# A change to a kernel

A Trainium2 kernel in Tile for eight cores. Each change is traced through the code before it is run; then its result is given, and at the end why.

## The reference

~~~python
import numpy as np
import jax
import jax.numpy as jnp
def _softmax(x, axis=-1):
    return jax.nn.softmax(x, axis=axis)
def _gelu(x):
    return jax.nn.gelu(x, approximate=True)
def _silu(x):
    return jax.nn.silu(x)
def _sigmoid(x):
    return jax.nn.sigmoid(x)
def _layernorm(x, axis=-1, eps=1e-05):
    m = jnp.mean(x, axis=axis, keepdims=True)
    v = jnp.var(x, axis=axis, keepdims=True)
    return (x - m) / jnp.sqrt(v + eps)
def _scatter_add(tgt, idx, src, axis=0):
    return tgt.at[idx].add(src)
def _segment_sum(src, seg, n):
    return jax.ops.segment_sum(src, seg, n)
kernel_name = 'mk_adaln_d1_jaxref_r8_ed8d82'
def setup_float32(seed: int=0):
    np.random.seed(seed)
    _w = jnp.asarray
    def _L0_attn_setup():
        import math
        import jax, jax.numpy as jnp
        import numpy as np
        B, T, E, H = (2, 256, 256, 16)
        D = E // H
        def _alibi_slopes(n):
            start = 2.0 ** (-2.0 ** (-(math.log2(n) - 3)))
            return np.array([start * start ** i for i in range(n)], dtype=np.float32)
        key = jax.random.key(0)
        ks = jax.random.split(key, 5)
        w_scale = 0.02
        return {'x': jax.random.normal(ks[0], (B, T, E), dtype=jnp.float32), 'Wq': jax.random.normal(ks[1], (E, E), dtype=jnp.float32) * w_scale, 'bq': jnp.zeros((E,), jnp.float32), 'Wk': jax.random.normal(ks[2], (E, E), dtype=jnp.float32) * w_scale, 'bk': jnp.zeros((E,), jnp.float32), 'Wv': jax.random.normal(ks[3], (E, E), dtype=jnp.float32) * w_scale, 'bv': jnp.zeros((E,), jnp.float32), 'Wo': jax.random.normal(ks[4], (E, E), dtype=jnp.float32) * w_scale, 'bo': jnp.zeros((E,), jnp.float32), 'slopes': jnp.asarray(_alibi_slopes(H))}
    _L0_attn_in = _L0_attn_setup()
    def _L0_ffn_setup():
        import jax, jax.numpy as jnp
        import numpy as np
        TOP_K = 4
        NUM_EXPERTS = 16
        key = jax.random.key(0)
        ks = jax.random.split(key, 6)
        B, S, H, I, E = (2, 128, 256, 224, NUM_EXPERTS)
        return {'x': jax.random.normal(ks[0], (B, S, H), dtype=jnp.float32), 'router_w': jax.random.normal(ks[1], (E, H), dtype=jnp.float32) * 0.02, 'expert_bias': jnp.zeros((E,), dtype=jnp.float32), 'gate_proj': jax.random.normal(ks[2], (E, H, I), dtype=jnp.float32) * 0.02, 'up_proj': jax.random.normal(ks[3], (E, H, I), dtype=jnp.float32) * 0.02, 'down_proj': jax.random.normal(ks[4], (E, I, H), dtype=jnp.float32) * 0.02}
    _L0_ffn_in = _L0_ffn_setup()
    _L0_c = _w((lambda *s: np.random.randn(*s).astype(np.float32) * 0.05)(1, 256))
    _L0_wmod = _w((lambda *s: np.random.randn(*s).astype(np.float32) * 0.05)(256, 6 * 256) * 256 ** (-0.5))
    _d = {'L0_attn_x': _L0_attn_in['x'], 'L0_attn_Wq': _L0_attn_in['Wq'], 'L0_attn_bq': _L0_attn_in['bq'], 'L0_attn_Wk': _L0_attn_in['Wk'], 'L0_attn_bk': _L0_attn_in['bk'], 'L0_attn_Wv': _L0_attn_in['Wv'], 'L0_attn_bv': _L0_attn_in['bv'], 'L0_attn_Wo': _L0_attn_in['Wo'], 'L0_attn_bo': _L0_attn_in['bo'], 'L0_attn_slopes': _L0_attn_in['slopes'], 'L0_ffn_router_w': _L0_ffn_in['router_w'], 'L0_ffn_expert_bias': _L0_ffn_in['expert_bias'], 'L0_ffn_gate_proj': _L0_ffn_in['gate_proj'], 'L0_ffn_up_proj': _L0_ffn_in['up_proj'], 'L0_ffn_down_proj': _L0_ffn_in['down_proj'], 'L0_c': _L0_c, 'L0_wmod': _L0_wmod}
    _x0 = _d['L0_attn_x']
    _d['L0_attn_x'] = jax.random.normal(jax.random.fold_in(jax.random.key(0), 1), (1, 1024, 256), dtype=_x0.dtype)
    del _x0
    return _d
def reference_float32(L0_attn_x, L0_attn_Wq, L0_attn_bq, L0_attn_Wk, L0_attn_bk, L0_attn_Wv, L0_attn_bv, L0_attn_Wo, L0_attn_bo, L0_attn_slopes, L0_ffn_router_w, L0_ffn_expert_bias, L0_ffn_gate_proj, L0_ffn_up_proj, L0_ffn_down_proj, L0_c, L0_wmod):
    def _L0_attn_ref(x, Wq, bq, Wk, bk, Wv, bv, Wo, bo, slopes):
        import math
        import jax, jax.numpy as jnp
        import numpy as np
        B, T, E, H = (2, 256, 256, 16)
        D = E // H
        def _alibi_slopes(n):
            start = 2.0 ** (-2.0 ** (-(math.log2(n) - 3)))
            return np.array([start * start ** i for i in range(n)], dtype=np.float32)
        b, t, e = x.shape
        h, d = (H, e // H)
        scaling = d ** (-0.5)
        q = (jnp.einsum('bte,fe->btf', x, Wq) + bq) * scaling
        k = jnp.einsum('bte,fe->btf', x, Wk) + bk
        v = jnp.einsum('bte,fe->btf', x, Wv) + bv
        q = q.reshape(b, t, h, d)
        k = k.reshape(b, t, h, d)
        v = v.reshape(b, t, h, d)
        scores = jnp.einsum('bihd,bjhd->bhij', q, k)
        pos = jnp.arange(t)
        alibi = -jnp.abs(pos[None, :] - pos[:, None]).astype(scores.dtype)
        scores = scores + slopes[:, None, None] * alibi
        probs = jax.nn.softmax(scores.astype(jnp.float32), axis=-1).astype(scores.dtype)
        out = jnp.einsum('bhij,bjhd->bihd', probs, v).reshape(b, t, e)
        return jnp.einsum('bte,fe->btf', out, Wo) + bo
    def _L0_ffn_ref(x, router_w, expert_bias, gate_proj, up_proj, down_proj):
        import jax, jax.numpy as jnp
        import numpy as np
        TOP_K = 4
        NUM_EXPERTS = 16
        logits = jnp.einsum('bsh,eh->bse', x, router_w) + expert_bias
        scores = jax.nn.softmax(logits, axis=-1)
        top_w, top_idx = jax.lax.top_k(scores, TOP_K)
        top_w = top_w / jnp.sum(top_w, axis=-1, keepdims=True)
        g = jnp.einsum('bsh,khe->bske', x, gate_proj)
        u = jnp.einsum('bsh,khe->bske', x, up_proj)
        act = jax.nn.silu(g) * u
        out = jnp.einsum('bske,keh->bskh', act, down_proj)
        sel = jnp.take_along_axis(out, top_idx[..., None], axis=2)
        return jnp.sum(sel * top_w[..., None], axis=2)
    x = L0_attn_x
    mod = (_silu(L0_c) @ L0_wmod).reshape(L0_c.shape[0], 6, 1, -1)
    sa, ca, ga, sb, cb, gb = (mod[:, 0], mod[:, 1], mod[:, 2], mod[:, 3], mod[:, 4], mod[:, 5])
    ga = (2 * (ga >= 0) - 1) * jnp.maximum(jnp.abs(ga), 0.25)
    gb = (2 * (gb >= 0) - 1) * jnp.maximum(jnp.abs(gb), 0.25)
    h = _layernorm(x, axis=-1) * (1 + ca) + sa
    x = x + ga * _L0_attn_ref(h, L0_attn_Wq, L0_attn_bq, L0_attn_Wk, L0_attn_bk, L0_attn_Wv, L0_attn_bv, L0_attn_Wo, L0_attn_bo, L0_attn_slopes)
    h = _layernorm(x, axis=-1) * (1 + cb) + sb
    x = x + gb * _L0_ffn_ref(h, L0_ffn_router_w, L0_ffn_expert_bias, L0_ffn_gate_proj, L0_ffn_up_proj, L0_ffn_down_proj)
    return x
_drawn_inputs = setup_float32
def setup_float32(seed=0):
    import zlib
    import numpy as np
    out = dict(_drawn_inputs(seed))
    spreads = {'L0_attn_bq': (0.0, 0.8),
     'L0_attn_bk': (0.0, 0.8),
     'L0_attn_bv': (0.0, 0.8),
     'L0_attn_bo': (0.0, 0.331),
     'L0_ffn_expert_bias': (0.0, 0.8)}
    factors = {'L0_attn_Wq': 8.0,
     'L0_attn_Wk': 8.0,
     'L0_attn_Wv': 8.0,
     'L0_attn_Wo': 6.051,
     'L0_attn_slopes': 8.0,
     'L0_ffn_router_w': 8.0,
     'L0_ffn_gate_proj': 8.0,
     'L0_ffn_up_proj': 8.0,
     'L0_ffn_down_proj': 8.0}
    for name, (base, spread) in spreads.items():
        noise = np.random.default_rng([zlib.crc32(name.encode()), seed]).standard_normal(out[name].shape)
        drawn = base * np.exp(spread * noise) if base else spread * noise
        out[name] = jnp.asarray(drawn.astype(out[name].dtype))
    for name, factor in factors.items():
        out[name] = (out[name] * factor).astype(out[name].dtype)
    return out
def setup_inputs():
    return {k: jnp.asarray(v).astype(jnp.bfloat16) for k, v in setup_float32(0).items()}
def reference(**inputs):
    out = reference_float32(**{k: v.astype(jnp.float32) for k, v in inputs.items()})
    return jax.tree.map(lambda v: v.astype(jnp.bfloat16), out)
~~~

## The kernel

This version passes the check below.

~~~python
import contextlib
import numpy as np
import concourse.bass as bass
from concourse import mybir
from concourse.replica_groups import get_cc_xor_peer_info
BF = mybir.dt.bfloat16
F32 = mybir.dt.float32
HF = mybir.dt.float16
ACT = mybir.ActivationFunctionType
ALU = mybir.AluOpType
SHIFT = 50.0
Z_LO, Z_HI = 1e-30, 1e33
def input_shard_spec():
    return {}
def _tables():
    p = np.arange(128)
    ident = np.eye(128, dtype=np.float32)
    negabs = -np.abs(p[:, None] - p[None, :]).astype(np.float32)
    d = p % 32
    mq = np.zeros((128, 128), np.float32)
    mq[d < 16] = 1.0
    mq[d == 16] = -4.0 * np.arange(128)
    mq[(d == 17) | (d == 18)] = 4.0
    mq[d == 19] = -4.0 * SHIFT
    gm = np.zeros((128, 128), np.float32)
    cs = np.zeros((128, 4), np.float32)
    for h in range(16):
        gm[h, (h % 4) * 32:(h % 4) * 32 + 32] = 1.0
        cs[h, h // 4] = 1.0
    cst = np.concatenate([ident, gm, cs, negabs, mq], axis=1).astype(np.float16)
    mk = np.zeros((8, 128, 8, 128), np.float32)
    lo = np.arange(128, dtype=np.float32)
    for pid in range(8):
        for k in range(8):
            jb = (pid + k) % 8
            s = float(np.sign(pid - jb))
            mk[pid, d < 16, k, :] = 1.0
            mk[pid, d == 16, k, :] = s
            mk[pid, d == 17, k, :] = s * (jb - pid) * 128.0
            mk[pid, d == 18, k, :] = s * lo
            mk[pid, d == 19, k, :] = 1.0
    return cst, mk.reshape(8 * 128, 1024).astype(np.float16)
def kernel(tc, ins, outs):
    nc = tc.nc
    out = outs[0]
    V, S, G, T = nc.vector, nc.scalar, nc.gpsimd, nc.tensor
    x = ins["L0_attn_x"]
    cst_np, mk_np = _tables()
    cst_d = nc.inline_tensor(cst_np, name="cst_tab")
    mk_d = nc.inline_tensor(mk_np, name="mk_tab")
    es = contextlib.ExitStack()
    sb = es.enter_context(tc.sbuf_pool(name="sb", bufs=1))
    pp = es.enter_context(tc.psum_pool(name="pp", bufs=1))
    Sb = [pp.tile([128, 2, 512], F32, name=f"S{i}") for i in range(2)]
    Ob = [pp.tile([128, 512], F32, name=f"O{i}") for i in range(2)]
    Pj = [pp.tile([128, 512], F32, name=f"J{i}")[:] for i in range(2)]
    rot = {"j": 0, "s": 0, "p": 0}
    def nxt(key, lst):
        rot[key] += 1
        return lst[rot[key] % len(lst)]
    def st(shape, dt, name):
        return sb.tile(shape, dt, name=name)
    xt = [st([128, 256], BF, f"xt{k}") for k in range(8)]
    ccol = st([128, 2], BF, "ccol")
    wm = st([128, 2, 1536], BF, "wm")
    cst = st([128, 516], HF, "cst")
    mk = st([128, 1024], HF, "mk")
    wqn = st([128, 2, 256], BF, "wqn")
    wkn = st([128, 2, 256], BF, "wkn")
    wvn = st([128, 2, 256], BF, "wvn")
    won = st([128, 2, 256], BF, "won")
    gk = st([16, 2, 32], BF, "gk")
    slbc = st([128, 16], BF, "slbc")
    ebbc = st([128, 16], BF, "ebbc")
    bvb = st([128, 2], BF, "bvb")
    bvc = st([128, 2], F32, "bvc")
    boc = st([128, 2], BF, "boc")
    rwn = st([16, 256], BF, "rwn")
    wgu = st([128, 16, 2, 2, 224], BF, "wgu")
    wdn = st([128, 28, 256], BF, "wdn")
    junk = st([128, 512], HF, "junk")
    es.enter_context(tc.manual_schedule(engines={mybir.EngineType.PE, mybir.EngineType.Activation,
                                                 mybir.EngineType.DVE, mybir.EngineType.SP,
                                                 mybir.EngineType.Pool}))
    S.preload_act_table_set("natural_log_exp_and_others")
    V.memset(gk[:], 0.0)
    V.memset(gk[:, 0, 17:20], 1.0)
    V.memset(gk[:, 1, 16:20], 1.0)
    V.memset(junk[:], 0.0)
    WkT = st([128, 2, 16, 32], BF, "WkT")
    WqT = st([128, 2, 16, 32], BF, "WqT")
    QBD = st([128, 4, 4, 128], HF, "QBD")
    Va = st([128, 8, 16, 17], HF, "Va")
    eps = st([128, 1], F32, "eps")
    V.memset(eps[:], 1e-5)
    V.memset(WkT[:], 0.0)
    V.memset(WqT[:], 0.0)
    V.memset(QBD[:], 0.0)
    V.memset(Va[:, :, :, 16:17], 1.0)
    wm_d = ins["L0_wmod"][:, :].rearrange("(p k) f -> p k f", k=2)
    def wn(ap):
        return ap.rearrange("(m p) e -> p m e", p=128)
    nc.sync.dma_start(out=ccol[:], in_=ins["L0_c"][0, :].rearrange("(p k) -> p k", k=2))
    wm_d = ins["L0_wmod"][:, :].rearrange("(p k) f -> p k f", k=2)
    def wn(ap):
        return ap.rearrange("(m p) e -> p m e", p=128)
    nc.scalar.dma_start(out=cst[:], in_=cst_d[:, :])
    nc.scalar.dma_start(out=wkn[:], in_=wn(ins["L0_attn_Wk"][:, :]))
    nc.scalar.dma_start(out=wqn[:], in_=wn(ins["L0_attn_Wq"][:, :]))
    nc.scalar.dma_start(out=wvn[:], in_=wn(ins["L0_attn_Wv"][:, :]))
    pid_s = nc.sync.partition_id()
    def ldx(k):
        off = ((pid_s + k) % 8) * 128
        nc.sync.dma_start(out=xt[k][:], in_=x[0, bass.ds(off, 128), :])
    ldx(0)
    ldx(1)
    nc.sync.dma_start(out=wm[:, :, 0:512], in_=wm_d[:, :, 0:512])
    nc.sync.dma_start(out=mk[:], in_=mk_d[bass.ds(pid_s * 128, 128), :])
    for k in range(2, 8):
        ldx(k)
    nc.sync.dma_start(out=wm[:, :, 512:1536], in_=wm_d[:, :, 512:1536])
    nc.sync.dma_start(out=won[:], in_=wn(ins["L0_attn_Wo"][:, :]))
    nc.sync.dma_start(out=rwn[:], in_=ins["L0_ffn_router_w"][:, :])
    with nc.allow_non_contiguous_dma("small bias vectors"):
        sl = ins["L0_attn_slopes"][:]
        G.dma_start(out=gk[:, 0, 16:17], in_=sl.rearrange("(h o) -> h o", o=1))
        G.dma_start(out=gk[:, 0, 0:16], in_=ins["L0_attn_bk"][:].rearrange("(h d) -> h d", d=16))
        G.dma_start(out=gk[:, 1, 0:16], in_=ins["L0_attn_bq"][:].rearrange("(h d) -> h d", d=16))
        G.dma_start(out=slbc[:], in_=sl.partition_broadcast(128))
    gp, up, dp = ins["L0_ffn_gate_proj"], ins["L0_ffn_up_proj"], ins["L0_ffn_down_proj"]
    dpf = dp[:, :, :].rearrange("e i h -> (e i) h").rearrange("(c p) h -> p c h", p=128)
    for g in range(4):
        es4 = slice(4 * g, 4 * g + 4)
        nc.sync.dma_start(out=wgu[:, es4, 0], in_=gp[es4].rearrange("e (p k) i -> p e k i", k=2))
        nc.sync.dma_start(out=wgu[:, es4, 1], in_=up[es4].rearrange("e (p k) i -> p e k i", k=2))
        nc.sync.dma_start(out=wdn[:, 7 * g:7 * g + 7], in_=dpf[:, 7 * g:7 * g + 7])
    ident = cst[:, 0:128]
    gmk = cst[0:16, 128:256]
    csl = cst[0:16, 256:260]
    negabs = cst[:, 260:388]
    mq = cst[:, 388:516]
    def warm(n, cols=512, bank=None):
        for _ in range(n):
            T.matmul((Sb[0][:, 0] if bank is None else bank)[:, 0:cols], lhsT=junk[:, 0:128], rhs=junk[:, 0:cols], start=True, stop=True)
    identb_t = st([128, 128], BF, "identb")
    mv = st([128, 8, 2], F32, "mv")
    rstd = st([128, 8], F32, "rstd")
    xh = [st([128, 2, 256], HF, f"xh{c}") for c in range(4)]
    hT = [st([128, 2, 256], HF, f"hT{c}") for c in range(4)]
    KT = [st([128, 4, 256], HF, f"KT{c}") for c in range(4)]
    Mq4 = st([128, 4, 128], HF, "Mq4")
    bst = [st([128, 6], F32, f"bst{i}") for i in range(4)]
    def ln_stats(k):
        V.bn_stats(out=bst[k % 4][:], in_=xt[k][:])
        V.bn_aggr(out=mv[:, k], in_=bst[k % 4][:])
    def ln_rstd(a, b):
        S.activation(out=rstd[:, a:b], in_=mv[:, a:b, 1], func=ACT.Ln, bias=eps[:])
        S.activation(out=rstd[:, a:b], in_=rstd[:, a:b], func=ACT.Exp, scale=-0.5)
    def ln_norm(k, eng=None):
        (eng or V).tensor_scalar(out=xh[k // 2][:, k % 2], in0=xt[k][:], scalar1=mv[:, k, 0:1],
                        scalar2=rstd[:, k:k + 1], op0=ALU.subtract, op1=ALU.mult)
    ce = st([128, 2], F32, "ce")
    sc = st([128, 2], F32, "sc")
    shl = st([128, 2, 2], BF, "shl")
    mod = st([128, 12], F32, "mod")
    mhl = st([128, 12, 2], F32, "mhl")
    wmv = wm[:].rearrange("p k (s u) -> p k s u", u=256)
    def modpart(lo, hi):
        mp = nxt("j", Pj)[:, 0:24].rearrange("p (a b) -> p a b", b=2)
        for ch in range(lo, hi):
            s, h = ch // 2, ch % 2
            for k in range(2):
                if s in (3, 4):
                    lw = wmv[:, k, s].rearrange("p (q two) -> p two q", two=2)[:, h]
                else:
                    lw = wmv[:, k, s, h * 128:(h + 1) * 128]
                T.matmul(mp[:, ch, :], lhsT=lw, rhs=shl[:, k, :], start=(ch == lo and k == 0),
                         stop=(ch == hi - 1 and k == 1), skip_group_check=True)
        V.tensor_copy(out=mhl[:, lo:hi], in_=mp[:, lo:hi])
        V.tensor_tensor(out=mod[:, lo:hi], in0=mhl[:, lo:hi, 0], in1=mhl[:, lo:hi, 1], op=ALU.add)
    def wtrans(src, dt=BF, bank=None):
        ps = (nxt("j", Pj) if bank is None else bank).bitcast(dt)[:, 0:512].rearrange("p (k m f) -> p k m f", k=2, m=2)
        for kk in range(2):
            for m in range(2):
                T.transpose(ps[:, kk, m, :], src[:, m, kk * 128:(kk + 1) * 128],
                            identb_t[:] if dt == BF else ident)
        return ps
    def padview(ps):
        return ps.rearrange("p k m (h d) -> p k (m h) d", d=16)
    gl = st([16, 2, 4, 32], HF, "gl")
    acol = st([128, 2, 4], F32, "acol")
    def fr_trans(c, split=False):
        ps = nxt("j", Pj).bitcast(HF)[:, 0:512].rearrange("p (k t) -> p k t", k=2)
        for kk in range(2):
            for b in range(2):
                T.transpose(ps[:, kk, b * 128:(b + 1) * 128], xh[c][:, b, kk * 128:(kk + 1) * 128], ident)
        for kk in range(2):
            if split and kk == 1:
                S.activation(out=hT[c][:, kk], in_=ps[:, kk], func=ACT.Identity, bias=mod[:, kk:kk + 1],
                             scale=mod[:, 2 + kk:3 + kk])
            else:
                V.tensor_scalar(out=hT[c][:, kk], in0=ps[:, kk], scalar1=mod[:, 2 + kk:3 + kk],
                                scalar2=mod[:, kk:kk + 1], op0=ALU.mult, op1=ALU.add)
    WkTf = WkT[:].rearrange("p k h d -> p k (h d)")
    WqTf = WqT[:].rearrange("p k h d -> p k (h d)")
    WvT = st([128, 2, 256], BF, "WvT")
    def fr_k_mm(c, half):
        ps = nxt("j", Pj).rearrange("p (a t) -> p a t", a=2)
        for c2 in range(2):
            cc = 2 * half + c2
            for kk in range(2):
                T.matmul(ps[:, c2], lhsT=WkTf[:, kk, cc * 128:(cc + 1) * 128], rhs=hT[c][:, kk],
                         start=(kk == 0), stop=(kk == 1))
        return ps
    def fr_k_ev(c, half, ps):
        for c2 in range(2):
            cc = 2 * half + c2
            V.scalar_tensor_tensor(out=KT[c][:, cc], in0=mk[:, c * 256:(c + 1) * 256],
                                   scalar=acol[:, 0, cc:cc + 1], in1=ps[:, c2], op0=ALU.mult, op1=ALU.add)
    def fr_k(c, half):
        fr_k_ev(c, half, fr_k_mm(c, half))
    qps = Ob[0][:].rearrange("p (a t) -> p a t", a=4)
    def fr_q_mm(half):
        for cc in range(2 * half, 2 * half + 2):
            T.matmul(qps[:, cc], lhsT=ident, rhs=Mq4[:, cc], start=True, stop=False)
            for kk in range(2):
                T.matmul(qps[:, cc], lhsT=WqTf[:, kk, cc * 128:(cc + 1) * 128], rhs=hT[0][:, kk, 0:128],
                         start=False, stop=(kk == 1))
    def fr_q_ev(half, r, eng):
        h2_ = slice(2 * half, 2 * half + 2)
        rs = slice(32 * r, 32 * r + 32)
        if eng is V:
            V.tensor_scalar(out=QBD[rs, h2_, r], in0=qps[rs, h2_], scalar1=0.25, scalar2=None, op0=ALU.mult)
        else:
            S.activation(out=QBD[rs, h2_, r], in_=qps[rs, h2_], func=ACT.Copy, scale=0.25)
    def fr_v(c):
        ps = nxt("j", Pj).rearrange("p (a t) -> p a t", a=2)
        for b in range(2):
            for kk in range(2):
                T.matmul(ps[:, b], lhsT=hT[c][:, kk, b * 128:(b + 1) * 128], rhs=WvT[:, kk],
                         start=(kk == 0), stop=(kk == 1))
        dst, src = Va[:, 2 * c:2 * c + 2, :, 0:16], ps.rearrange("p b (h d) -> p b h d", d=16)
        if c == 0:
            S.activation(out=dst, in_=src, func=ACT.Copy)
        else:
            V.tensor_copy(out=dst, in_=src)
    slI = st([128, 4, 4, 128], HF, "slI")
    slv = slbc[:].rearrange("p (c r) -> p c r", r=4)
    for c in range(4):
        G.tensor_tensor(out=slI[:, c], in0=ident.unsqueeze(1).broadcast_to([128, 4, 128]),
                        in1=slv[:, c].unsqueeze(2).broadcast_to([128, 4, 128]), op=ALU.mult)
    with nc.allow_non_contiguous_dma("small bias vectors"):
        G.dma_start(out=bvb[:], in_=ins["L0_attn_bv"][:].rearrange("(k p) -> p k", p=128))
        G.dma_start(out=boc[:], in_=ins["L0_attn_bo"][:].rearrange("(k p) -> p k", p=128))
        G.dma_start(out=ebbc[:], in_=ins["L0_ffn_expert_bias"][:].partition_broadcast(128))
    land = st([128, 8, 256], BF, "land")
    warm(5)
    V.tensor_copy(out=identb_t[:], in_=ident)
    S.activation(out=ce[:], in_=ccol[:], func=ACT.Exp, scale=-1.0)
    psk = wtrans(wkn)
    S.activation(out=WkT[:, :, :, 0:16], in_=padview(psk), func=ACT.Copy)
    V.tensor_scalar(out=ce[:], in0=ce[:], scalar1=1.0, scalar2=None, op0=ALU.add)
    V.reciprocal(out=ce[:], in_=ce[:])
    V.tensor_tensor(out=sc[:], in0=ce[:], in1=ccol[:], op=ALU.mult)
    V.tensor_copy(out=shl[:, :, 0], in_=sc[:])
    V.tensor_tensor(out=shl[:, :, 1], in0=sc[:], in1=shl[:, :, 0], op=ALU.subtract)
    V.tensor_copy(out=gk[:, 1, 17:19], in_=gk[:, 0, 16:17].broadcast_to([16, 2]))
    for q in range(2):
        V.tensor_tensor(out=gl[:, q], in0=gk[:, q].unsqueeze(1).broadcast_to([16, 4, 32]),
                        in1=gmk.rearrange("p (r d) -> p r d", d=32), op=ALU.mult)
    warm(1)
    psq = wtrans(wqn, bank=Sb[1][:, 0])
    S.activation(out=WqT[:, :, :, 0:16], in_=padview(psq), func=ACT.Copy)
    psv = wtrans(wvn, bank=Ob[1][:])
    S.activation(out=WvT[:].rearrange("p k f -> p (k f)"), in_=psv.rearrange("p k m f -> p (k m f)"),
                 func=ACT.Copy)
    aps = nxt("j", Pj)[:, 0:8].rearrange("p (q c) -> p q c", q=2)
    for q in range(2):
        T.matmul(aps[:, q], lhsT=gl[:, q].rearrange("p r d -> p (r d)"), rhs=csl, start=(q == 0),
                 stop=(q == 1), skip_group_check=True)
    ln_stats(0)
    V.tensor_copy(out=acol[:], in_=aps)
    ln_stats(1)
    ln_rstd(0, 2)
    for cc in range(4):
        V.tensor_scalar(out=Mq4[:, cc], in0=mq, scalar1=acol[:, 1, cc:cc + 1], scalar2=None, op0=ALU.mult)
    warm(2)
    modpart(0, 4)
    V.tensor_scalar(out=mod[:, 2:4], in0=mod[:, 2:4], scalar1=1.0, scalar2=None, op0=ALU.add)
    ln_norm(0)
    ln_norm(1)
    warm(3)
    fr_trans(0, True)
    warm(2)
    fr_q_mm(0)
    kp0 = fr_k_mm(0, 0)
    fr_q_mm(1)
    kp1 = fr_k_mm(0, 1)
    ln_stats(2)
    ln_stats(3)
    for r in range(4):
        fr_q_ev(0, r, S)
    ln_rstd(2, 4)
    fr_k_ev(0, 0, kp0)
    fr_q_ev(1, 0, V)
    fr_q_ev(1, 1, V)
    fr_k_ev(0, 1, kp1)
    warm(2)
    def qrest():
        fr_q_ev(1, 2, S)
        fr_q_ev(1, 3, S)
        ln_norm(2)
        ln_norm(3)
    def st47():
        for k in range(4, 8):
            ln_stats(k)
    def rs47():
        ln_rstd(4, 8)
        for k in range(4, 8):
            ln_norm(k, G)
        G.memset(land[:], 0.0)
    Pt = [st([128, 2, 4, 128], BF, f"P{i}") for i in range(4)]
    oh = [Ob[i][:, 0:136].rearrange("p (h d) -> p h d", d=17) for i in range(2)]
    def s_mm(b, hh):
        ps = nxt("s", Sb)
        c, off = b // 2, (b % 2) * 128
        for c2 in range(2):
            cc = 2 * hh + c2
            if b == 0:
                T.matmul(ps[:, c2], lhsT=negabs, rhs=slI[:, cc], start=True, stop=False)
            T.matmul(ps[:, c2], lhsT=KT[c][:, cc, off:off + 128], rhs=QBD[:, cc], start=(b != 0), stop=True)
        P = nxt("p", Pt)
        S.activation(out=P[:].rearrange("p a r q -> p a (r q)"), in_=ps[:], func=ACT.Exp)
        return P
    def pv_mm(b, hh, P, first, last):
        for c2 in range(2):
            for r in range(4):
                h = 4 * (2 * hh + c2) + r
                T.matmul(oh[hh][:, h % 8], lhsT=P[:, c2, r], rhs=Va[:, b, h],
                         start=first and c2 == 0 and r == 0, stop=last and c2 == 1 and r == 3,
                         skip_group_check=True)
    def attention(order, work):
        slots = [(b, hh) for b in order for hh in range(2)]
        pend = []
        n = 0
        for i, (b, hh) in enumerate(slots):
            P = s_mm(b, hh)
            pend.append((b, hh, P))
            for f in work[i] if i < len(work) else []:
                f()
            if len(pend) > 1:
                pv_mm(*pend.pop(0), first=n < 2, last=n >= 14)
                n += 1
        half_norm(0)
        pv_mm(*pend.pop(0), first=False, last=True)
        half_done(0)
        half_norm(1)
        half_done(1)
    sg = st([128, 2, 2], F32, "sg")
    ga = st([128, 2, 2], F32, "ga")
    wos = st([128, 2, 256], HF, "wos")
    WoT = st([128, 2, 256], HF, "WoT")
    gab = st([128, 2, 2], BF, "gab")
    xres = st([128, 256], F32, "xres")
    gbb = st([128, 256], F32, "gbb")
    rwT = st([128, 2, 16], BF, "rwT")
    ebh = st([128, 16], F32, "ebh")
    def prep1():
        modpart(4, 12)
        V.tensor_scalar(out=mod[:, 8:10], in0=mod[:, 8:10], scalar1=1.0, scalar2=None, op0=ALU.add)
        gv = mod[:].rearrange("p (a s k) -> p a s k", a=2, s=3)[:, :, 2]
        V.tensor_scalar(out=sg[:], in0=gv, scalar1=0.0, scalar2=2.0, op0=ALU.is_ge, op1=ALU.mult)
        V.tensor_scalar(out=sg[:], in0=sg[:], scalar1=-1.0, scalar2=None, op0=ALU.add)
        V.tensor_tensor(out=ga[:], in0=gv, in1=sg[:], op=ALU.mult)
        V.scalar_tensor_tensor(out=ga[:], in0=ga[:], scalar=0.25, in1=sg[:], op0=ALU.max, op1=ALU.mult)
        for m in range(2):
            V.tensor_scalar(out=wos[:, m], in0=won[:, m], scalar1=ga[:, 0, m:m + 1], scalar2=None,
                            op0=ALU.mult)
        V.tensor_tensor(out=gab[:, 0], in0=ga[:, 0], in1=boc[:], op=ALU.mult)
        V.tensor_copy(out=gab[:, 1], in_=ga[:, 1])
        V.tensor_copy(out=bvc[:], in_=bvb[:])
        V.tensor_scalar(out=ebh[:], in0=ebbc[:], scalar1=0.5, scalar2=None, op0=ALU.mult)
    def prep2():
        ps = wtrans(wos, HF)
        V.tensor_copy(out=WoT[:].rearrange("p k f -> p (k f)"), in_=ps.rearrange("p k m f -> p (k m f)"))
    def prep3():
        bps = nxt("j", Pj).rearrange("p (q m f) -> p q m f", q=2, m=2)
        for q in range(2):
            for m in range(2):
                T.matmul(bps[:, q, m], lhsT=gab[:, q, m:m + 1].broadcast_to([128, 128]), rhs=ident,
                         start=True, stop=True)
        V.tensor_tensor(out=xres[:], in0=bps[:, 0].rearrange("p m f -> p (m f)"), in1=xt[0][:], op=ALU.add)
        V.tensor_copy(out=gbb[:], in_=bps[:, 1].rearrange("p m f -> p (m f)"))
        rps = nxt("j", Pj).bitcast(BF)[:, 0:32].rearrange("p (k e) -> p k e", k=2)
        rwv = rwn[:].rearrange("e (p k) -> e k p", k=2)
        for k in range(2):
            T.transpose(rps[:, k], rwv[:, k], identb_t[0:16, 0:16])
        V.tensor_scalar(out=rwT[:], in0=rps, scalar1=0.5, scalar2=None, op0=ALU.mult)
    work = [[qrest, lambda: fr_v(0)], [lambda: fr_trans(1), st47], [lambda: fr_k(1, 0), rs47], [lambda: fr_k(1, 1)],
            [lambda: fr_v(1)],
            [lambda: fr_trans(2), prep1], [lambda: fr_k(2, 0)], [lambda: fr_k(2, 1)], [lambda: fr_v(2)],
            [lambda: fr_trans(3), prep2], [lambda: fr_k(3, 0)], [lambda: fr_k(3, 1)], [lambda: fr_v(3)], [prep3]]
    rz = st([128, 16], F32, "rz")
    an = st([128, 16, 16], HF, "an")
    aT = st([128, 2, 128], HF, "aT")
    x2 = st([128, 256], F32, "x2")
    bs2 = st([128, 6], F32, "bs2")
    mv2 = st([128, 2], F32, "mv2")
    rs2 = st([128, 1], F32, "rs2")
    x2h = st([128, 256], HF, "x2h")
    h2 = st([128, 2, 128], HF, "h2")
    lg = st([128, 16], F32, "lg")
    t8 = st([128, 8], F32, "t8")
    nb = st([128, 1], F32, "nb")
    zr = st([128, 16], F32, "zr")
    th = st([128, 16], F32, "th")
    dn = st([128, 16], F32, "dn")
    ex = st([128, 16], F32, "ex")
    wt = st([128, 16], F32, "wt")
    sm = st([128, 1], F32, "sm")
    xps_l = []
    def half_norm(i):
        hs = slice(8 * i, 8 * i + 8)
        V.reciprocal(out=rz[:, hs], in_=oh[i][:, :, 16])
        V.tensor_tensor(out=an[:, hs], in0=oh[i][:, :, 0:16],
                        in1=rz[:, hs].unsqueeze(2).broadcast_to([128, 8, 16]), op=ALU.mult)
    def half_done(i):
        hs = slice(8 * i, 8 * i + 8)
        tps = Pj[0].bitcast(HF)[:, 0:128]
        T.transpose(tps, an[:, hs].rearrange("p h d -> p (h d)"), ident)
        V.tensor_scalar(out=aT[:, i], in0=tps, scalar1=bvc[:, i:i + 1], scalar2=None, op0=ALU.add)
        warm(1)
        T.matmul(Pj[1][:, 0:256], lhsT=aT[:, i], rhs=WoT[:, i], start=(i == 0), stop=(i == 1))
    def chain():
        V.tensor_tensor(out=x2[:], in0=Pj[1][:, 0:256], in1=xres[:], op=ALU.add)
        V.bn_stats(out=bs2[:], in_=x2[:])
        V.bn_aggr(out=mv2[:], in_=bs2[:])
        S.activation(out=rs2[:], in_=mv2[:, 1:2], func=ACT.Ln, bias=eps[:])
        S.activation(out=rs2[:], in_=rs2[:], func=ACT.Exp, scale=-0.5)
        S.preload_act_table(ACT.Silu)
        V.tensor_scalar(out=x2h[:], in0=x2[:], scalar1=mv2[:, 0:1], scalar2=rs2[:], op0=ALU.subtract,
                        op1=ALU.mult)
        warm(6)
        hps = [Pj[k].bitcast(HF)[:, 0:128] for k in range(2)]
        x2v = x2h[:].rearrange("p (q k) -> p k q", k=2)
        for k in range(2):
            T.transpose(hps[k], x2v[:, k], ident)
        V.tensor_scalar(out=h2[:, 0], in0=hps[0], scalar1=mod[:, 8:9], scalar2=mod[:, 6:7], op0=ALU.mult,
                        op1=ALU.add)
        S.activation(out=h2[:, 1], in_=hps[1], func=ACT.Identity, bias=mod[:, 7:8], scale=mod[:, 9:10])
    def router():
        warm(1)
        lps = Ob[1][:, 0:16]
        for k in range(2):
            T.matmul(lps, lhsT=h2[:, k], rhs=rwT[:, k], start=(k == 0), stop=(k == 1))
        V.tensor_tensor(out=lg[:], in0=lps, in1=ebh[:], op=ALU.add)
        V.max(out=t8[:], in_=lg[:])
        S.activation(out=th[:], in_=lg[:], func=ACT.Tanh, bias=t8[:, 0:1], scale=-1.0)
        V.memset(t8[:, 4:8], 3.0e38)
        V.match_replace(out=zr[:], in_to_replace=t8[:], in_values=lg[:], imm_value=-3.0e38)
        V.tensor_scalar(out=dn[:], in0=th[:], scalar1=1.0, scalar2=None, op0=ALU.add)
        V.reciprocal(out=dn[:], in_=dn[:])
        V.scalar_tensor_tensor(out=ex[:], in0=th[:], scalar=-1.0, in1=dn[:], op0=ALU.add, op1=ALU.mult)
        V.scalar_tensor_tensor(out=wt[:], in0=zr[:], scalar=-3.0e38, in1=ex[:], op0=ALU.is_equal,
                               op1=ALU.mult, accum_out=sm[:])
    act = st([128, 16 * 224], BF, "act")
    actT = st([128, 28, 128], BF, "actT")
    silb = [st([128, 2, 224], BF, f"sil{i}") for i in range(3)]
    fps = Ob[0][:, 0:256]
    def gu_mm(pr, ps):
        for e2 in range(2):
            for k in range(2):
                T.matmul(ps[e2][:, 0:448], lhsT=h2[:, k], rhs=wgu[:, 2 * pr + e2, :, k, :],
                         start=(k == 0), stop=(k == 1))
    def gu_act(pr, ps):
        sl_ = silb[pr % 3]
        if len(ps) == 3:
            S.activation(out=sl_[:], in_=ps[2][:, :, 0:224], func=ACT.Silu)
        else:
            for e2 in range(2):
                S.activation(out=sl_[:, e2], in_=ps[e2][:, 0:224], func=ACT.Silu)
        for e2 in range(2):
            e = 2 * pr + e2
            V.scalar_tensor_tensor(out=act[:, e * 224:(e + 1) * 224], in0=ps[e2][:, 224:448],
                                   scalar=wt[:, e:e + 1], in1=sl_[:, e2], op0=ALU.mult, op1=ALU.mult)
    tb = [Ob[1][:], Pj[0], Pj[1]]
    def tr(i):
        g, half = divmod(i, 2)
        c0, n = (7 * g, 3) if half == 0 else (7 * g + 3, 4)
        ps = tb[i % 3].bitcast(BF)[:, 0:512].rearrange("p (a t) -> p a t", a=4)
        for j in range(n):
            T.transpose(ps[:, j], act[:, (c0 + j) * 128:(c0 + j + 1) * 128], identb_t[:])
        if half == 1:
            S.activation(out=actT[:, c0:c0 + n], in_=ps[:, 0:n], func=ACT.Copy)
        else:
            V.tensor_copy(out=actT[:, c0:c0 + n], in_=ps[:, 0:n])
    def down(i):
        g, half = divmod(i, 2)
        c0, n = (7 * g, 3) if half == 0 else (7 * g + 3, 4)
        for ch in range(c0, c0 + n):
            T.matmul(fps, lhsT=actT[:, ch], rhs=wdn[:, ch], start=(ch == 0), stop=(ch == 27))
    flag_v = []
    def ffn(first):
        sv = [[b[:, 0], b[:, 1], b[:]] for b in Sb]
        bufs = [sv[0], sv[1], Pj, sv[0], sv[1], sv[0], sv[1], sv[0]]
        gu_mm(0, bufs[0])
        gu_mm(1, bufs[1])
        gu_mm(2, bufs[2])
        gu_act(0, bufs[0])
        gu_act(1, bufs[1])
        gu_act(2, bufs[2])
        if first:
            guard_mm()
            guard_flag()
        for p in range(3, 8):
            gu_mm(p, bufs[p])
            tr(p - 3)
            gu_act(p, bufs[p])
            if p >= 4:
                down(p - 4)
            if first and p == 6:
                flag_v.append(nc.values_load(flag[0:1, 0:1], min_val=0, max_val=1))
        for i in range(5, 8):
            tr(i)
            down(i - 1)
        down(7)
    okg = st([128, 2, 16], BF, "okg")
    ones = st([128, 1], BF, "ones")
    cnt = st([1, 1], F32, "cnt")
    flag = st([1, 1], mybir.dt.int32, "flag")
    G.memset(ones[:], 1.0)
    def guard_rows():
        G.tensor_scalar(out=okg[:, 0], in0=rz[:], scalar1=1.0 / Z_HI, scalar2=None, op0=ALU.is_ge)
        G.tensor_scalar(out=okg[:, 1], in0=rz[:], scalar1=1.0 / Z_LO, scalar2=None, op0=ALU.is_le)
    def guard_mm():
        T.matmul(Ob[0][0:1, 256:288], lhsT=ones[:], rhs=okg[:].rearrange("p a h -> p (a h)"), start=True, stop=True)
    def guard_flag():
        V.tensor_reduce(out=cnt[:], in_=Ob[0][0:1, 256:288], op=ALU.add, axis=mybir.AxisListType.X)
        V.tensor_scalar(out=flag[:], in0=cnt[:], scalar1=4096.0, scalar2=None, op0=ALU.is_equal)
    rowmax = st([128, 16], F32, "rowmax")
    selA = st([128, 4, 128], HF, "selA")
    def true_max_shift():
        for h in range(16):
            cc, r = divmod(h, 4)
            ps = nxt("s", Sb)
            pv = ps[:].rearrange("p a f -> p (a f)")
            for c in range(4):
                T.matmul(pv[:, c * 256:(c + 1) * 256], lhsT=QBD[:, cc, r], rhs=KT[c][:, cc], start=(c % 2 == 0),
                         stop=(c % 2 == 1 and c != 1), skip_group_check=True)
                if c == 1:
                    T.matmul(pv[:, 0:128], lhsT=slI[:, cc, r], rhs=negabs, start=False, stop=True,
                             skip_group_check=True)
            V.tensor_reduce(out=rowmax[:, h:h + 1], in_=pv, op=ALU.max, axis=mybir.AxisListType.X)
        V.memset(selA[:], 0.0)
        V.tensor_scalar(out=selA[:].rearrange("p c (r d) -> p c r d", d=32)[:, :, :, 19],
                        in0=rowmax[:].rearrange("p (c r) -> p c r", r=4), scalar1=-1.0, scalar2=None, op0=ALU.mult)
        for cc in range(4):
            T.matmul(Pj[0][:, cc * 128:(cc + 1) * 128], lhsT=selA[:, cc], rhs=ident, start=True, stop=True)
        dps = Pj[0].rearrange("p (c q) -> p c q", c=4)
        for r in range(4):
            rs = slice(32 * r, 32 * r + 32)
            V.tensor_tensor(out=QBD[rs, :, r], in0=QBD[rs, :, r], in1=dps[rs], op=ALU.add)
    order = [1, 0, 2, 3, 4, 5, 6, 7]
    attention(order, work)
    guard_rows()
    chain()
    router()
    ffn(True)
    with tc.If(flag_v[0] == 0, preferred_fallthrough_block=False):
        true_max_shift()
        attention(order, [])
        chain()
        router()
        ffn(False)
    y = st([128, 256], F32, "y")
    yb = st([128, 256], BF, "yb")
    V.reciprocal(out=sm[:], in_=sm[:])
    V.scalar_tensor_tensor(out=y[:], in0=fps, scalar=sm[:], in1=gbb[:], op0=ALU.mult, op1=ALU.mult)
    V.tensor_tensor(out=yb[:], in0=y[:], in1=x2[:], op=ALU.add)
    with tc.collective(replica_groups=[list(range(8))], shared_outs=[land[:]], sems=1) as cc:
        for arm in tc.SwitchCoreId([mybir.EngineType.Pool], n=128):
            rank = arm.logical % 8
            base = arm.logical - rank
            if rank == 0:
                tot = 0
                for r in range(1, 8):
                    info = get_cc_xor_peer_info(base + r, r, node_id_4=arm.node_id_4)
                    tot += bin(info.peer_dma_mask).count("1")
                cc.wait_entry_barrier(synchronizes=[land[:]])
                cc.wait_inc(cc.sems[0], tot, acquire=[land[:]])
            else:
                info = get_cc_xor_peer_info(base + rank, rank, node_id_4=arm.node_id_4)
                cc.remote_dma(land[:, rank, :], yb[:], remote_sem=cc.sems[0], pid=info.peer_pid,
                              routing_id=info.peer_routing_id, dma_engine_mask=info.peer_dma_mask)
    nc.sync.dma_start(out=out[0, 0:128, :], in_=yb[:])
    nc.scalar.dma_start(out=out[0, 128:1024, :].rearrange("(r p) f -> p r f", p=128), in_=land[:, 1:8, :])
    es.close()
~~~

## The check

Each version is built for the chip and then run in the instruction-level simulator with its race detector on. The run must end, and the outputs must be finite and agree with the reference within bounds. A version can fail by a data race, a semaphore race, a deadlock, NaN or inf, wrong values, a read of memory that it has not written, or a refusal by the build. The simulator fills memory that was never written with NaN and refuses most reads of bytes that still belong to an earlier tile. Tile gives a tile its slot at its first write; tiles of one tag take their slots in the order in which the code first writes them, while other ready work may be reordered; a deadlock over slots is found when the kernel is built. The race detector takes semaphore waits and drains, with what follows from them, as order. Queue order serves between TensorE's matmuls and transposes, except in the row-tile case below; on another engine it does not order a compute instruction's write after an earlier compute instruction's read, whatever the distance. It also counts as data races, when nothing orders them, two engines on one PSUM bank and 32-partition quadrant, reads included; two matmuls from different row tiles of one tiling mode into one bank and quadrant; and two Pool instructions in which different Q7 cores both read or both write the same 16 partitions, the cores being counted from each operand's start partition. A wait on an engine's compute instruction covers its earlier compute instructions. Most reads of SBUF or PSUM bytes last written under another tensor's name are refused, padding included.

## Change 1, to the kernel above

~~~diff
--- before.py
+++ after.py
@@ -8,8 +8,8 @@
 HF = mybir.dt.float16
 ACT = mybir.ActivationFunctionType
 ALU = mybir.AluOpType
-SHIFT = 50.0
-Z_LO, Z_HI = 1e-30, 1e33
+SHIFT = 70.0
+Z_LO, Z_HI = 1e-20, 1e33
 def input_shard_spec():
     return {}
 def _tables():
~~~

### Trace

1. Hunk 1, line one: `SHIFT = 50.0` becomes 70.0. It reaches only `mq[d == 19] = -4.0 * SHIFT` in `_tables`, so rows 19, 51, 83, 115 of the fp16 table in `cst`, then `Mq4`, `qps` (bank `Ob[0]`) and `QBD`. Line two: `Z_LO` 1e-30 becomes 1e-20, which reaches only `scalar1=1.0 / Z_LO` in `guard_rows`. No buffer, tag, shape, semaphore or instruction count moves.

2. Is 70 carried exactly? Table entry -280 is exact in fp16. `gk[:, 1, 16:20]` is 1.0 and only 17:19 is overwritten by the slope, so `acol[:, 1]` at d=19 is 1 and `Mq4` holds -280. `fr_q_mm` adds it through `ident`; the padded `WqT` columns there are zero. `fr_q_ev` scales by 0.25, giving -70 in `QBD`. `KT` row 19 is `mk`=1 times `acol[:, 0]`=1. Each score gets exactly -70, and softmax cancels it.

3. Does the first pass stay in range? q and k have std about 256^0.5 * 0.16 = 2.56, with bias about 2.7. A score has std about 2.7 * 2.7 * 4 * 0.25 = 7. Slopes run 5.66, 4, ... 0.03. For the steepest head only a few neighbours count, so the lowest row log-sum over 1024 rows is roughly -10 to -14. Z is then about e^-82 = 2e-36 and `rz` about 4e35, below 3.4e38. Inf would need a log-sum below about -18.7, which looks unlikely. High scores near 45 give e^-25, harmless.

4. Does the guard trip? Limit Z >= 1e-20 = e^-46 with shift 70 requires a log-sum of at least 24. Head 0 rows typically sit between -5 and 12. So on every core `okg[:, 1]` holds many zeros, the sum from `guard_mm` is below 4096, and `flag` is 0. Before, the limit was a log-sum of -19, probably met everywhere. The change therefore makes the body of `tc.If(flag_v[0] == 0, ...)` run on all eight cores. The verdict rests on that body.

5. `true_max_shift`, h=0: cc=0, r=0. c=0 starts bank 0, columns 0:256; c=1 has start False on 256:512, whose bits were cleared by c=0, so it overwrites, as the Trainium skill's PSUM page describes. Then `slI` times `negabs` adds the diagonal bias on 0:128, whose bits are set. c=2 starts bank 1, c=3 fills its second half. Middle h=6: cc=1, r=2, same columns in the other `Sb`. Last h=15: cc=3, r=3. `rowmax` receives the max of all 1024 shifted scores, every column written.

6. Is the max put back correctly? `selA` is zeroed, then column r*32+19 gets -rowmax. `selA[:, cc].T @ ident` puts -rowmax[q] in partition 32r+19 of `Pj[0]`. Four matmuls with start=True share the bank at disjoint columns; clearing bits leaves earlier data, and none accumulates later. `QBD[rs, :, r]` adds `dps[rs]`: -70 - (max-70) = -max. fp16 rounding is common to a row and head, so it cancels. The result does not depend on SHIFT.

7. Are the repeat pass's operands still alive? `KT`, `Va`, `slI`, `WoT`, `bvc`, `xres`, `h2`'s `mod`, `rwT`, `wgu`, `wdn` have no later overwriter, since every tile has its own name with bufs=1. `work` is empty, so none is rebuilt. `pv_mm` gets `first=n < 2` with fresh `n`, so `Ob` banks restart. The repeat pass has Z of order 1, finite.

8. Do stale first-pass results leak? `x2`, `lg`, `t8`, `sm`, `wt`, `act`, `actT` are all rewritten by `chain`, `router`, `ffn(False)`; `down` restarts `fps` at ch=0. The final `V.reciprocal(out=sm[:]...)` comes after the If. `rz` is re-written by V after Pool's reads, but those reads precede `guard_mm`, whose flag gates the branch.

9. Engine conflicts in the branch: `tensor_reduce` reads `Sb` while PE fills the other buffer; reuse two heads later is a tile dependency that Tile guards with semaphores, per bank. `Pj[0]` to V likewise. All matmuls there contract over 128 partitions, so no row tiles mix. `QBD` and `dps` start in the same partition quadrant. No Pool work lies inside.

10. Do the cores still meet? The collective follows the If on every core and its counts are untouched; delay is not deadlock. How the builder lowers the If is not printed.

11. Weighing: the change swaps the fast answer for the recomputed one, whose arithmetic traces as right. The riskiest new access is the update of `QBD`, closed by `in1=dps[rs], op=ALU.add`, with the matching row of `KT` equal to 1. Remaining risk is an overflow of `rz` in the first pass or a race in the branch. Forecast: pass.

Verdict before the run: it passes the check (chance of passing: 80 in 100).

### Result

The version passed the check.

## Why change 1 passed

A near version produced NaN or inf:

~~~text
concourse.bass_interp.WorkerFailure: Worker process crashed during simulation: 1 (exit code 1), 2 (exit code 1), 3 (exit code 1), 4 (exit code 1), 5 (exit code 1), 6 (exit code 1), 7 (exit code 1), 8 (exit code 1)
Worker 1 raised bass_rust.NonfiniteError: rz_343 has 11488 nonfinite elements, 70.1171875%
(The other workers' errors are in this exception's `raised`, and on stderr.)
~~~

From that version to this one:

~~~diff
--- before.py
+++ after.py
@@ -9,5 +9,5 @@
 ACT = mybir.ActivationFunctionType
 ALU = mybir.AluOpType
-SHIFT = 100.0
+SHIFT = 70.0
 Z_LO, Z_HI = 1e-20, 1e33
 def input_shard_spec():
~~~

The easiest place to break was `V.reciprocal(out=rz[:, hs], in_=oh[i][:, :, 16])` in the first attention pass, which runs before any guard. Every score carries -SHIFT there, so `rz` overflows once Z falls below about 2.9e-39, or e^-88.7. With `SHIFT = 70.0` that needs a log-sum under about -18.7. With 100.0 it needs one only under about 11.3.

The near version, differing only in that line, stopped at 100.0: `rz_343 has 11488 nonfinite elements, 70.1171875%`, which is 11488 of 16384, while one core's `rz` holds 128 × 16 = 2048 values; the message's count basis is not printed, but the share is. That 70.0 keeps `rz` finite is shown by the pass; the two log-sum limits come from the code.

`Z_LO` = 1e-20 then demands a log-sum of at least about 23.9. Rows that overflowed at 100.0 lie far below that, so on worker 1, likely on all cores, `flag` is 0 and `tc.If(flag_v[0] == 0` runs. The result survives because `true_max_shift` replaces -SHIFT by the row maximum through `in1=dps[rs], op=ALU.add`, and `attention`, `chain`, `router` and `ffn(False)` rewrite `x2`, `sm` and `fps`, all that the output reads and that depends on the shift. Which arm ran is inferred, not printed.

The trace in hindsight. The forecast was right. Steps 3, 4 and 6 decided it: finite `rz` in the first pass, a tripped guard, and a correct new shift. Recounted: 1e-20 is e^-46.05, so the limit is 23.9; 1e-30 with 50 gave -19.1; `rz` overflows below -18.7. Step 5 has one false detail, which does not touch the verdict: `nxt("s", Sb)` alternates between two tiles, so h=6, six calls after h=0, uses the same `Sb` as h=0, not the other one (h=15 uses the other). Step 3's "looks unlikely" and step 4's "typically sit between -5 and 12" were estimates. The pass settles that no `rz` overflowed at 70.0; the near run's 70% supports the tripped guard on worker 1 only, the other workers' errors not being shown. Step 10 left the lowering of the If open; the simulator accepted it, which says nothing of a chip run (not run).

To carry over. When a constant shift before an exponential and the limit of its guard change together, check both that the unguarded first pass stays finite, its reciprocal included, and that the fallback recomputes everything the output reads that depends on the shift.
